# A change to a kernel

A Trainium2 kernel in raw Bass. Each change is traced through the code before it is run; then its result is given, and at the end why.

## The inputs

The reference program's inputs, by name, type and shape:

~~~text
r_dense: float32 [512, 13]
r_indices: int32 [26, 512]
L0_rec_emb_tables: float32 [26, 12500, 128]
L0_rec_bw0: float32 [13, 512]
L0_rec_bb0: float32 [512]
L0_rec_bw1: float32 [512, 256]
L0_rec_bb1: float32 [256]
L0_rec_bw2: float32 [256, 128]
L0_rec_bb2: float32 [128]
L0_rec_tw0: float32 [479, 1024]
L0_rec_tb0: float32 [1024]
L0_rec_tw1: float32 [1024, 1024]
L0_rec_tb1: float32 [1024]
L0_rec_tw2: float32 [1024, 512]
L0_rec_tb2: float32 [512]
L0_rec_tw3: float32 [512, 256]
L0_rec_tb3: float32 [256]
L0_rec_tw4: float32 [256, 1]
L0_rec_tb4: float32 [1]
~~~

## The kernel

This version passes the check below. Lines that stand in the diff are not repeated here, as marked.

~~~python
from contextlib import ExitStack
import concourse.bass as bass
from concourse import mybir
ALU = mybir.AluOpType
ACT = mybir.ActivationFunctionType
F32 = mybir.dt.float32
F32R = mybir.dt.float32r
I32 = mybir.dt.int32
U32 = mybir.dt.uint32
# ... lines 10 to 48 stand in the diff
        def sem(name):
            return ctx.enter_context(nc.semaphore(name))
        place = [(nc.sbuf_base + 31) // 32 * 32]
        def at(name, shape, dt, offset):
            return nc.alloc_sbuf_tensor_at(name, shape, dt, offset=offset)
        def new(name, shape, dt=F32):
            size = 4
            for n in shape[1:]:
                size *= n
            offset = place[0]
            place[0] += (size + 31) // 32 * 32
            return at(name, shape, dt, offset), offset
        def parts(name, shape):
# ... lines 62 to 84 stand in the diff
        w5, _ = new("w5", [P, n4])
        b5, _ = new("b5", [P, 1])
# ... lines 87 to 100 stand in the diff
        idx_i = at("idx_i", [n_tab, B], I32, zs_at)
        idx_n = at("idx_n", [n_tab, B], F32, zs_at + 4 * B)
        idx_f = at("idx_f", [n_tab, B], F32, zs_at + 8 * B)
        early = [w3_at]
        def new_early(name, shape, dt=F32):
            size = 4
            for n in shape[1:]:
                size *= n
            early[0] += (size + 31) // 32 * 32
            return at(name, shape, dt, early[0] - (size + 31) // 32 * 32)
        bot0 = new_early("bot0", [P, U0 // P, B])
        bot1 = new_early("bot1", [P, U1 // P, B])
        bw0s = new_early("bw0s", [n_dense, U0])
        bw1s = new_early("bw1s", [P, U0 // P, U1])
        bw2s = new_early("bw2s", [P, U1 // P, emb])
        den = new_early("den", [P, CHUNKS * n_dense])
        denT = new_early("denT", [n_dense, B])
        brow = new_early("brow", [7, P])
        bcol = new_early("bcol", [P, 7])
        b0 = new_early("b0", [P, n1])
        xh = new_early("x_hi", [P, B], F32R)
        xl = new_early("x_lo", [P, B], F32R)
        assert early[0] <= w3_at + 2 * 4 * K2 * n3
        feat_ps = [ctx.enter_context(nc.psum_tensor(f"feat_ps{i}", [P, BANK], F32)) for i in range(2)]
# ... lines 125 to 130 stand in the diff
        idx_in, den_in, bias_in, bot_w_in = sem("idx_in"), sem("den_in"), sem("bias_in"), sem("bot_w_in")
        prow_in, b0_in, tail_in = sem("prow_in"), sem("b0_in"), sem("tail_in")
        w_in = [sem(f"w_in{i}") for i in range(9)]
# ... lines 134 to 164 stand in the diff
        @block.gpsimd
        def _(pool):
            pool.memset(ident[:, :], 0.0).then_inc(ident_step, 1)
# ... lines 168 to 197 stand in the diff
            sp.dma_start(brow[4:6, :], bb1.rearrange("(m p) -> m p", p=P)).then_inc(bias_in, DMA)
            sp.dma_start(brow[6:7, :], bb2.rearrange("(m p) -> m p", p=P)).then_inc(bias_in, DMA)
            sp.dma_start(bw1s[:, :, :], bw1.rearrange("(k p) n -> p k n", p=P)).then_inc(bot_w_in, DMA)
# ... lines 201 to 207 stand in the diff
            sp.dma_start(w4raw[:, :, :], tw3.rearrange("(k p) n -> p k n", p=P)).then_inc(w_in[W4], DMA)
            sp.dma_start(b1[:, :], tb1.partition_broadcast(P)).then_inc(tail_in, DMA)
            sp.dma_start(b2[:, :], tb2.partition_broadcast(P)).then_inc(tail_in, DMA)
            sp.dma_start(b3[:, :], tb3.partition_broadcast(P)).then_inc(tail_in, DMA)
            sp.dma_start(w5[:, :], tw4.rearrange("n o -> (n o)").partition_broadcast(P)).then_inc(tail_in, DMA)
            sp.dma_start(b5[:, :], tb4.partition_broadcast(P)).then_inc(tail_in, DMA)
            for c in range(CHUNKS):
                sp.wait_ge(sum_read[0], c + 1)
                sp.wait_ge(sum_read[1], c + 1)
                stage = (sums, xpart)[c % 2]
                sp.dma_start(xpart_dram[c * P * n1:(c + 1) * P * n1].rearrange("(p n) -> p n", p=P), stage[:, :]).then_inc(xp_stored[c % 2], DMA)
            w3_rows = tw2.rearrange("(k p) n -> p k n", p=P)
            for i in range(2):
                sp.dma_start(w3raw[:, 4 * i:4 * i + 4, :], w3_rows[:, 4 * i:4 * i + 4, :]).then_inc(w_in[W3A + i], DMA)
            sp.wait_ge(xp_stored[0], DMA * (CHUNKS // 2))
            sp.wait_ge(xp_stored[1], DMA * (CHUNKS // 2))
            sp.dma_start(xpart[:, :], xpart_dram[0:P * n1].rearrange("(p n) -> p n", p=P)).then_inc(xp_loaded, DMA)
            def pairs_through_dram(start, copied, stored):
                flat = gram_dram[bass.ds(start, GRAM)]
                by_row = flat[0:NF * JW * P].rearrange("(i j b) -> i j b", i=NF, j=JW)
                skewed = flat.rearrange("(i j b) -> i j b", i=NF, j=JW + 1)
                sp.wait_ge(gram_even, copied)
                sp.wait_ge(gram_odd, copied)
                sp.dma_start(by_row[:, JA:NF, :], zs[32:32 + NF, 0:NF - JA, :]).then_inc(gram_stored, DMA)
# ... lines 232 to 249 stand in the diff
                gram_at = sp.snap((c + 1) * GRAM)
                sp.wait_ge(sum_read[0], shared)
                sp.wait_ge(sum_read[1], shared)
                sp.dma_start(xpart[:, :], xpart_dram[bass.ds(xpart_at, P * n1)].rearrange("(p n) -> p n", p=P)).then_inc(xp_loaded, DMA)
                pairs_through_dram(gram_at, copied, stored)
            sp.wait_ge(prob_done, 1)
            sp.dma_start(out.rearrange("(p c) o -> p (c o)", c=CHUNKS), prob[:, :]).then_inc(out_done, DMA)
            sp.wait_ge(out_done, DMA)
        @block.scalar
        def _(act):
            def cut(i):
                act.wait_ge(w_in[i], 3 * DMA if i == W1 else DMA)
# ... lines 262 to 331 stand in the diff
        def _(dve):
# ... lines 333 to 372 stand in the diff
                dve.tensor_copy(logit[:, bass.ds(c, 1)], dotc[:, :]).then_inc(logit_done, 1)
            steps = [0]
            def link(ins):
                steps[0] += 1
                ins.then_inc(chain, 1)
                dve.wait_ge(chain, steps[0])
            dve.wait_ge(idx_in, 2 * DMA)
            link(dve.tensor_scalar(idx_n[:, :], idx_i[:, :], 0.0, float(vocab), ALU.is_lt, ALU.mult))
            link(dve.tensor_tensor(idx_f[:, :], idx_n[:, :], idx_i[:, :], ALU.add))
            link(dve.tensor_scalar(idx_n[:, :], idx_f[:, :], 0.0, float(vocab - 1), ALU.max, ALU.min))
            link(dve.tensor_scalar(idx_f[:, :], idx_n[:, :], tbase[:, 0:1], None, ALU.add))
            dve.wait_ge(early_turned, 1)
            dve.tensor_copy(rows[:, :], turn_ps[0][:, 0:CHUNKS * n_tab]).then_inc(turn_lo[0], 1)
# ... lines 386 to 399 stand in the diff
                if c >= 2:
# ... lines 401 to 459 stand in the diff
            def product(dst, left, right, first, last):
                pe.matmul(dst, left[0], right[0], start=first, stop=False)
# ... lines 462 to 554 stand in the diff
            for c in range(CHUNKS):
                t = pe.transpose(turn_ps[0][:, c * n_tab:(c + 1) * n_tab], by_chunk[:, c, :], ident[0:n_tab, 0:n_tab])
            t.then_inc(early_turned, 1)
            pe.wait_ge(den_in, DMA)
            for c in range(CHUNKS):
                t = pe.transpose(turn_ps[1][0:n_dense, c * P:(c + 1) * P], den[:, c * n_dense:(c + 1) * n_dense],
# ... lines 561 to 607 stand in the diff
def kernel(**inputs):
    import numpy as np
    import concourse.bacc as bacc
    from concourse.bass_utils import run_bass_kernel_spmd
    nc = bacc.Bacc("TRN2", target_bir_lowering=False, num_devices=1)
    arrays, args = {}, []
    def give(name, a):
        arrays[name] = a
        args.append(nc.dram_tensor(name, a.shape, mybir.dt.from_np(a.dtype), kind="ExternalInput").ap())
    for name in _INS:
        give(f"in_{name}", np.ascontiguousarray(inputs[name]))
    n_tab, vocab, emb = inputs["L0_rec_emb_tables"].shape
    give("pair_row", np.array(pair_rows(n_tab + 1, emb), np.uint32))
    give("table_base", (np.arange(n_tab, dtype=np.float32) * vocab).reshape(n_tab, 1))
    batch = inputs["r_dense"].shape[0]
    args.append(nc.dram_tensor("out_0", (batch, 1), F32, kind="ExternalOutput").ap())
    dlrm_program(nc, *args)
    r = run_bass_kernel_spmd(nc, [arrays], core_ids=[0])
    return r.results[0]["out_0"]
~~~

## The check

Each version is built for the chip and then run in the instruction-level simulator with its race detector on. The run must end, and the outputs must be finite and agree with the reference within bounds. A version can fail by a data race, a semaphore race, a deadlock, NaN or inf, wrong values, a read of memory that it has not written, or a refusal by the build. The simulator fills memory that was never written with NaN and refuses most reads of bytes that still belong to an earlier tile.

## Change 1, to the kernel above

~~~diff
--- before.py
+++ after.py
@@ -10,39 +10,29 @@
 P = 128
 BANK = 512
 GROUPS = (4, 3, 3, 3) * 2
-SLOTS = 4
 DMA = 16
 def pair_rows(n_feat, first_row):
-    table = [[first_row] * 3 for _ in range(P)]
     def row(i, j):
         a, b = min(i, j % n_feat), max(i, j % n_feat)
         return first_row + a * n_feat - a * (a + 1) // 2 + b - a - 1
-    for q in range(4):
-        for i in range(n_feat):
-            for t in range(3):
-                table[32 * q + i][t] = row(i, i + 1 + 3 * q + t)
-    for t in range(3):
-        for r in range(5):
-            table[n_feat + r][t] = row(5 * t + r, 5 * t + r + 13)
-        for r in range(4):
-            table[32 + n_feat + r][t] = row(15 + 4 * t + r, 15 + 4 * t + r + 13)
-    return table
+    near = [[row(i, i + 1 + 3 * q + t) for t in range(3)] for i in range(n_feat) for q in range(4)]
+    far = [[row(n_feat // 3 * t + r, n_feat // 3 * t + r + 13) for t in range(3)] for r in range(n_feat // 3)]
+    return near + far
 def dlrm_program(nc, dense, indices, tables, bw0, bb0, bw1, bb1, bw2, bb2,
                  tw0, tb0, tw1, tb1, tw2, tb2, tw3, tb3, tw4, tb4, pair_row, table_base, out):
     B, n_dense = dense.shape
     n_tab, vocab, emb = tables.shape
     CHUNKS = B // P
     NF = n_tab + 1
-    FS = NF + 1
     n1, n2, n3, n4 = tw0.shape[1], tw1.shape[1], tw2.shape[1], tw3.shape[1]
     U0, U1 = bw0.shape[1], bw1.shape[1]
     K1, K2, K3 = n1 // P, n2 // P, n3 // P
     NG = len(GROUPS)
     FIRST = [sum(GROUPS[:g]) for g in range(NG)]
-    SLOT0 = [sum(GROUPS[:s]) for s in range(SLOTS)]
     ZS = 16
     ZR = P // ZS
     JA = 14
+    PK = NF * (NF - 1) // 2 // 3
     JW = NF + 13
     assert (emb, NF, n1, n2, n3, n4) == (P, 27, 1024, 1024, 512, 256) and sum(GROUPS) == n_tab
     with ExitStack() as ctx:
@@ -62,23 +52,25 @@
             hi, hi_at = new(name + "_hi", shape, F32R)
             lo, lo_at = new(name + "_lo", shape, F32R)
             return hi, lo, at(name + "_raw", shape, F32, lo_at), hi_at, lo_at
-        w1h, w1l, w1raw, _, _ = parts("w1", [P, 3, n1])
+        w1h, w1l, w1raw, _, _ = parts("w1", [PK, 3, n1])
         w2h, w2l, w2raw, _, _ = parts("w2", [P, K1, n2])
         w3h, w3l, w3raw, w3_at, _ = parts("w3", [P, K2, n3])
         w4h, w4l, w4raw, _, _ = parts("w4", [P, K3, n4])
-        fh, _ = new("feat_hi", [P, P, FS], F32R)
-        fl, _ = new("feat_lo", [P, P, FS], F32R)
-        rh, _ = new("pair_hi", [P, 3, P], F32R)
-        rl, _ = new("pair_lo", [P, 3, P], F32R)
+        feat, _ = new("feat", [P, P, NF])
+        rh, _ = new("pair_hi", [PK, 3, P], F32R)
+        rl, _ = new("pair_lo", [PK, 3, P], F32R)
         rraw = rl[:, :, :].bitcast(F32)
         h1h, h1_at = new("h1_hi", [P, K1, P], F32R)
         h1l, h1l_at = new("h1_lo", [P, K1, P], F32R)
         h2h, _ = new("h2_hi", [P, K2, P], F32R)
         h2l, _ = new("h2_lo", [P, K2, P], F32R)
-        gat, _ = new("gathered", [P, sum(GROUPS[:SLOTS]), emb])
+        h3h, _ = new("h3_hi", [P, K3, P], F32R)
+        h3l, _ = new("h3_lo", [P, K3, P], F32R)
+        gat, _ = new("gathered", [P, n_tab, emb])
         zs, zs_at = new("gram", [P, JA, P])
         xpart, _ = new("xpart", [P, n1])
         sums, _ = new("sums", [P, n1])
+        sums3, _ = new("sums3", [P, n3])
         b1, _ = new("b1", [P, n2])
         b2, _ = new("b2", [P, n3])
         b3, _ = new("b3", [P, n4])
@@ -87,14 +79,12 @@
         xT, _ = new("xT", [P, B])
         ident, _ = new("ident", [P, P])
         rows, _ = new("rows", [P, CHUNKS * n_tab], U32)
-        prow, _ = new("prow", [P, 3], U32)
+        prow, _ = new("prow", [PK, 3], U32)
         tbase, _ = new("tbase", [n_tab, 1])
         dotc, _ = new("dotc", [P, 1])
         logit, _ = new("logit", [P, CHUNKS])
         prob, _ = new("prob", [P, CHUNKS])
         assert place[0] <= nc.sbuf_usable_end, place[0] - nc.sbuf_usable_end
-        h3h = at("h3_hi", [P, K3, P], F32R, h1_at)
-        h3l = at("h3_lo", [P, K3, P], F32R, h1l_at)
         w0h = at("w0_hi", [P, n1], F32R, h1_at)
         w0l = at("w0_lo", [P, n1], F32R, h1l_at)
         w0raw = at("w0_raw", [P, n1], F32, h1l_at)
@@ -125,6 +115,7 @@
         gram_ps = [ctx.enter_context(nc.psum_tensor(f"gram_ps{i}", [P, BANK], F32)) for i in range(2)]
         sum_ps = [ctx.enter_context(nc.psum_tensor(f"sum_ps{i}", [P, BANK], F32)) for i in range(2)]
         turn_ps = [ctx.enter_context(nc.psum_tensor(f"turn_ps{i}", [P, BANK], F32)) for i in range(2)]
+        early_ps = [sum_ps[0], sum_ps[1], gram_ps[0], gram_ps[1]]
         GRAM = NF * (JW + 1) * P
         gram_dram = nc.dram_tensor("gram_dram", (CHUNKS * GRAM,), F32, kind="Internal").ap()
         xpart_dram = nc.dram_tensor("xpart_dram", (CHUNKS * P * n1,), F32, kind="Internal").ap()
@@ -134,31 +125,33 @@
         w_hi, w_lo = sem("w_hi"), sem("w_lo")
         ident_step, ident_ready = sem("ident_step"), sem("ident_ready")
         chain = sem("vector_chain")
-        cleared = sem("cleared")
         early_turned, bcol_ready = sem("early_turned"), sem("bcol_ready")
-        bot_full, bot_read = sem("bot_full"), sem("bot_read")
-        x_hi, x_lo = sem("x_hi_ready"), sem("x_lo_ready")
+        bot_full = sem("bot_full")
+        bot_act, bot_dve = sem("bot_read_scalar"), sem("bot_read_vector")
+        x_hi, x_raw, x_lo = sem("x_hi_ready"), sem("x_ready"), sem("x_lo_ready")
         xp_full = sem("xp_full")
         xp_stored = [sem(f"xp_stored{i}") for i in range(2)]
         xp_loaded = sem("xp_loaded")
-        slot_loaded = [sem(f"slot_loaded{s}") for s in range(SLOTS)]
+        loaded = [sem(f"group_loaded{g}") for g in range(NG)]
         turned = sem("features_turned")
-        feat_hi, feat_lo = sem("feat_hi_ready"), sem("feat_lo_ready")
+        feat_x, feat_even, feat_odd = sem("feat_x"), sem("feat_even"), sem("feat_odd")
         gram_done = sem("gram_done")
         gram_even, gram_odd = sem("gram_even"), sem("gram_odd")
         gram_stored, pair_loaded = sem("gram_stored"), sem("pair_loaded")
         pair_hi, pair_lo = sem("pair_hi_ready"), sem("pair_lo_ready")
         sum_full = [sem(f"sum_full{i}") for i in range(2)]
+        third_full, fourth_full = sem("third_full"), sem("fourth_full")
         sum_read = [sem(f"sum_read{i}") for i in range(2)]
+        third_read, fourth_read = sem("third_read"), sem("fourth_read")
         turn_full = [sem(f"turn_full{i}") for i in range(2)]
         turn_hi = [sem(f"turn_hi{i}") for i in range(2)]
         turn_lo = [sem(f"turn_lo{i}") for i in range(2)]
         dot_done, logit_done, prob_done, out_done = (
             sem("dot_done"), sem("logit_done"), sem("prob_done"), sem("out_done"))
-        W0, W2A, W1, W3A, W4 = 0, 1, 5, 6, 8
+        W0, W1, W2A, W3A, W4 = 0, 1, 2, 6, 8
         piece = [(w0h[:, :], w0l[:, :], w0raw[:, :])]
+        piece += [(w1h[:, :, :], w1l[:, :, :], w1raw[:, :, :])]
         piece += [(w2h[:, 2 * i:2 * i + 2, :], w2l[:, 2 * i:2 * i + 2, :], w2raw[:, 2 * i:2 * i + 2, :]) for i in range(4)]
-        piece += [(w1h[:, :, :], w1l[:, :, :], w1raw[:, :, :])]
         piece += [(w3h[:, 4 * i:4 * i + 4, :], w3l[:, 4 * i:4 * i + 4, :], w3raw[:, 4 * i:4 * i + 4, :]) for i in range(2)]
         piece += [(w4h[:, :, :], w4l[:, :, :], w4raw[:, :, :])]
         block = ctx.enter_context(nc.Block())
@@ -168,30 +161,29 @@
             pool.wait_ge(ident_step, 1)
             pool.affine_select(out=ident[:, :], in_=ident[:, :], compare_op=ALU.not_equal, fill=1.0,
                                base=0, pattern=[[-1, P]], channel_multiplier=1).then_inc(ident_ready, 1)
+            pool.wait_ge(prow_in, DMA)
+            for t in range(3):
+                pool.indirect_dma_start(
+                    out=w1raw[:, t, :], out_offset=None, in_=tw0,
+                    in_offset=bass.IndirectOffsetOnAxis(ap=prow[:, t:t + 1], axis=0),
+                ).then_inc(w_in[W1], DMA)
             pool.wait_ge(turn_lo[0], 1)
             all_rows = tables.rearrange("t v e -> (t v) e")
             for c in range(CHUNKS):
                 for g, size in enumerate(GROUPS):
-                    s, fill = g % SLOTS, NG // SLOTS * c + g // SLOTS
-                    if fill > 0:
-                        pool.wait_ge(turned, NG * c + g - SLOTS + 1)
-                    for k in range(size):
-                        col = c * n_tab + FIRST[g] + k
+                    if c > 0:
+                        pool.wait_ge(turned, NG * (c - 1) + g + 1)
+                    for k in range(FIRST[g], FIRST[g] + size):
+                        col = c * n_tab + k
                         pool.indirect_dma_start(
-                            out=gat[:, SLOT0[s] + k, :], out_offset=None, in_=all_rows,
+                            out=gat[:, k, :], out_offset=None, in_=all_rows,
                             in_offset=bass.IndirectOffsetOnAxis(ap=rows[:, col:col + 1], axis=0),
-                        ).then_inc(slot_loaded[s], DMA)
-                if c == 0:
-                    pool.wait_ge(prow_in, DMA)
-                    for t in range(3):
-                        pool.indirect_dma_start(
-                            out=w1raw[:, t, :], out_offset=None, in_=tw0,
-                            in_offset=bass.IndirectOffsetOnAxis(ap=prow[:, t:t + 1], axis=0),
-                        ).then_inc(w_in[W1], DMA)
+                        ).then_inc(loaded[g], DMA)
         @block.sync
         def _(sp):
             sp.dma_start(idx_i[:, :], indices).then_inc(idx_in, DMA)
             sp.dma_start(tbase[:, :], table_base).then_inc(idx_in, DMA)
+            sp.dma_start(prow[:, :], pair_row).then_inc(prow_in, DMA)
             sp.dma_start(den[:, :], dense.rearrange("(p c) k -> p (c k)", c=CHUNKS)).then_inc(den_in, DMA)
             sp.dma_start(bw0s[:, :], bw0).then_inc(bot_w_in, DMA)
             sp.dma_start(brow[0:4, :], bb0.rearrange("(m p) -> m p", p=P)).then_inc(bias_in, DMA)
@@ -201,7 +193,6 @@
             sp.dma_start(bw2s[:, :, :], bw2.rearrange("(k p) n -> p k n", p=P)).then_inc(bot_w_in, DMA)
             sp.dma_start(w0raw[:, :], tw0[0:P, :]).then_inc(w_in[W0], DMA)
             sp.dma_start(b0[:, :], tb0.partition_broadcast(P)).then_inc(b0_in, DMA)
-            sp.dma_start(prow[:, :], pair_row).then_inc(prow_in, DMA)
             w2_rows = tw1.rearrange("(k p) n -> p k n", p=P)
             for i in range(4):
                 sp.dma_start(w2raw[:, 2 * i:2 * i + 2, :], w2_rows[:, 2 * i:2 * i + 2, :]).then_inc(w_in[W2A + i], DMA)
@@ -232,18 +223,13 @@
                 sp.dma_start(by_row[0:13, 1:JA, :], zs[0:13, 1:JA, :]).then_inc(gram_stored, DMA)
                 sp.dma_start(by_row[14:NF, NF:JW, :], zs[14:NF, 0:13, :]).then_inc(gram_stored, DMA)
                 sp.wait_ge(gram_stored, stored)
-                for q in range(4):
-                    sp.dma_start(rraw[32 * q:32 * q + NF, :, :],
-                                 skewed[:, 1 + 3 * q:4 + 3 * q, :]).then_inc(pair_loaded, DMA)
-                far = skewed[:, 13, :]
-                sp.dma_start(rraw[NF:NF + 5, :, :],
-                             far[0:15, :].rearrange("(t r) b -> r t b", t=3)).then_inc(pair_loaded, DMA)
-                sp.dma_start(rraw[32 + NF:32 + NF + 4, :, :],
-                             far[15:NF, :].rearrange("(t r) b -> r t b", t=3)).then_inc(pair_loaded, DMA)
-            sp.wait_ge(cleared, 3)
+                sp.dma_start(rraw[0:4 * NF, :, :].rearrange("p t b -> p (t b)"),
+                             skewed[:, 1:13, :].rearrange("i (q t) b -> i q (t b)", q=4)).then_inc(pair_loaded, DMA)
+                sp.dma_start(rraw[4 * NF:PK, :, :],
+                             skewed[:, 13, :].rearrange("(t r) b -> r t b", t=3)).then_inc(pair_loaded, DMA)
             pairs_through_dram(0, ZR, 3 * DMA)
             with sp.Fori(0, CHUNKS - 1) as c:
-                shared = sp.snap(3 * c + CHUNKS + 1)
+                shared = sp.snap(2 * c + CHUNKS + 1)
                 copied = sp.snap(ZR * c + 2 * ZR)
                 stored = sp.snap(3 * DMA * c + 6 * DMA)
                 xpart_at = sp.snap((c + 1) * (P * n1))
@@ -262,70 +248,71 @@
                 act.activation(piece[i][0], piece[i][2], ACT.Copy).then_inc(w_hi, 1)
             def bottom_feature(c):
                 act.wait_ge(gram_done, ZR * c)
-                act.activation(fh[:, :, 0], xT[:, bass.ds(c * P, P)], ACT.Copy).then_inc(feat_hi, 1)
+                act.activation(feat[:, :, 0], xT[:, bass.ds(c * P, P)], ACT.Copy).then_inc(feat_x, 1)
             def features(c, g):
                 n = GROUPS[g]
                 act.wait_ge(turned, NG * c + g + 1)
-                act.activation(fh[:, :, 1 + FIRST[g]:1 + FIRST[g] + n],
-                               feat_ps[g % 2][:, 0:n * P].rearrange("p (f b) -> p b f", f=n),
-                               ACT.Copy).then_inc(feat_hi, 1)
+                act.activation(feat[:, :, 1 + FIRST[g]:1 + FIRST[g] + n],
+                               feat_ps[0][:, 0:n * P].rearrange("p (f b) -> p b f", f=n),
+                               ACT.Copy).then_inc(feat_even, 1)
             def gram_out(c):
                 act.wait_ge(gram_stored, 3 * DMA * c)
                 for r in range(0, ZR, 2):
                     act.wait_ge(gram_done, ZR * c + r + 1)
-                    table = gram_ps[0][0:NF, 0:ZS * FS].rearrange("p (s j) -> p j s", s=ZS)
+                    table = gram_ps[0][0:NF, 0:ZS * NF].rearrange("p (s j) -> p j s", s=ZS)
                     act.activation(zs[0:NF, 0:JA, r * ZS:(r + 1) * ZS], table[:, 0:JA, :],
                                    ACT.Copy).then_inc(gram_even, 1)
                     act.activation(zs[32:32 + NF, 0:NF - JA, r * ZS:(r + 1) * ZS], table[:, JA:NF, :],
                                    ACT.Copy).then_inc(gram_even, 1)
             def pairs(c):
-                act.wait_ge(pair_loaded, 6 * DMA * (c + 1))
+                act.wait_ge(pair_loaded, 2 * DMA * (c + 1))
                 act.activation(rh[:, :, :], rraw[:, :, :], ACT.Copy).then_inc(pair_hi, 1)
             def relu_hi(dst, half, count):
                 act.wait_ge(turn_full[half], count)
                 act.activation(dst, turn_ps[half][:, :].rearrange("p (k b) -> p k b", b=P),
                                ACT.Relu).then_inc(turn_hi[half], 1)
+            def bottom_relu(n, dst):
+                act.wait_ge(bot_full, n + 1)
+                act.activation(dst, early_ps[n % 4][:, :], ACT.Relu, bias=bcol[:, n:n + 1]).then_inc(bot_act, 1)
             act.wait_ge(bcol_ready, 1)
-            for n in range(7):
-                act.wait_ge(bot_full, n + 1)
-                dst = bot0[:, n, :] if n < 4 else bot1[:, n - 4, :] if n < 6 else xT[:, :]
-                act.activation(dst, sum_ps[n % 2][:, :], ACT.Relu, bias=bcol[:, n:n + 1]).then_inc(bot_read, 1)
-            act.wait_ge(bot_read, 7)
-            act.activation(xh[:, :], xT[:, :], ACT.Copy).then_inc(x_hi, 1)
+            bottom_relu(0, bot0[:, 0, :])
+            bottom_relu(2, bot0[:, 2, :])
             cut(W0)
-            act.wait_ge(cleared, 3)
-            act.activation(fh[:, :, 0], xT[:, 0:P], ACT.Copy).then_inc(feat_hi, 1)
-            for g in range(NG):
-                features(0, g)
-                if 2 <= g < 6:
-                    cut(W2A + g - 2)
+            cut(W1)
+            bottom_relu(4, bot1[:, 0, :])
+            features(0, 0)
+            cut(W2A)
+            act.wait_ge(bot_full, 7)
+            act.activation(xh[:, :], early_ps[2][:, :], ACT.Relu, bias=bcol[:, 6:7]).then_inc(x_hi, 1)
+            features(0, 2)
+            act.wait_ge(x_raw, 1)
+            act.activation(feat[:, :, 0], xT[:, 0:P], ACT.Copy).then_inc(feat_x, 1)
+            cut(W2A + 1)
+            features(0, 4)
+            cut(W2A + 2)
+            cut(W2A + 3)
+            features(0, 6)
             gram_out(0)
-            for i in (W1, W3A, W3A + 1, W4):
+            for i in (W3A, W3A + 1, W4):
                 cut(i)
             pairs(0)
+            relu_hi(h1h[:, 0:4, :], 0, 1)
+            relu_hi(h1h[:, 4:8, :], 1, 1)
+            def second_out(c):
+                relu_hi(h2h[:, 0:4, :], 0, 2 * c + 2)
+                relu_hi(h2h[:, 4:8, :], 1, 3 * c + 2)
             with act.Fori(0, CHUNKS - 1) as c:
                 bottom_feature(c + 1)
-                features(c + 1, 0)
-                features(c + 1, 1)
-                relu_hi(h1h[:, 0:4, :], 0, 3 * c + 1)
-                features(c + 1, 2)
-                features(c + 1, 3)
-                relu_hi(h1h[:, 4:8, :], 1, 2 * c + 1)
-                features(c + 1, 4)
-                features(c + 1, 5)
-                relu_hi(h2h[:, 0:4, :], 0, 3 * c + 2)
-                features(c + 1, 6)
-                features(c + 1, 7)
-                relu_hi(h2h[:, 4:8, :], 1, 2 * c + 2)
+                for g in range(0, NG, 2):
+                    features(c + 1, g)
                 gram_out(c + 1)
-                relu_hi(h3h[:, :, :], 0, 3 * c + 3)
+                second_out(c)
                 pairs(c + 1)
-            c = CHUNKS - 1
-            relu_hi(h1h[:, 0:4, :], 0, 3 * c + 1)
-            relu_hi(h1h[:, 4:8, :], 1, 2 * c + 1)
-            relu_hi(h2h[:, 0:4, :], 0, 3 * c + 2)
-            relu_hi(h2h[:, 4:8, :], 1, 2 * c + 2)
-            relu_hi(h3h[:, :, :], 0, 3 * c + 3)
+                relu_hi(h3h[:, :, :], 1, 3 * c + 3)
+                relu_hi(h1h[:, 0:4, :], 0, 2 * c + 3)
+                relu_hi(h1h[:, 4:8, :], 1, 3 * c + 4)
+            second_out(CHUNKS - 1)
+            relu_hi(h3h[:, :, :], 1, 3 * CHUNKS)
             act.wait_ge(logit_done, CHUNKS)
             act.activation(prob[:, :], logit[:, :], ACT.Sigmoid, bias=b5[:, 0:1]).then_inc(prob_done, 1)
         @block.vector
@@ -333,40 +320,39 @@
             def cut(i):
                 dve.wait_ge(w_hi, i + 1)
                 dve.tensor_tensor(piece[i][1], piece[i][2], piece[i][0].bitcast(F32), ALU.subtract).then_inc(w_lo, 1)
-            def bottom_feature(c):
-                dve.wait_ge(feat_hi, (NG + 1) * c + 1)
-                dve.tensor_tensor(fl[:, :, 0], xT[:, bass.ds(c * P, P)], fh[:, :, 0].bitcast(F32),
-                                  ALU.subtract).then_inc(feat_lo, 1)
             def features(c, g):
                 n = GROUPS[g]
-                dve.wait_ge(feat_hi, (NG + 1) * c + g + 2)
-                cols = slice(1 + FIRST[g], 1 + FIRST[g] + n)
-                dve.tensor_tensor(fl[:, :, cols], feat_ps[g % 2][:, 0:n * P].rearrange("p (f b) -> p b f", f=n),
-                                  fh[:, :, cols].bitcast(F32), ALU.subtract).then_inc(feat_lo, 1)
+                dve.wait_ge(turned, NG * c + g + 1)
+                dve.tensor_copy(feat[:, :, 1 + FIRST[g]:1 + FIRST[g] + n],
+                                feat_ps[1][:, 0:n * P].rearrange("p (f b) -> p b f", f=n)).then_inc(feat_odd, 1)
             def gram_out(c):
                 dve.wait_ge(gram_stored, 3 * DMA * c)
                 for r in range(1, ZR, 2):
                     dve.wait_ge(gram_done, ZR * c + r + 1)
-                    table = gram_ps[1][0:NF, 0:ZS * FS].rearrange("p (s j) -> p j s", s=ZS)
+                    table = gram_ps[1][0:NF, 0:ZS * NF].rearrange("p (s j) -> p j s", s=ZS)
                     dve.tensor_copy(zs[0:NF, 0:JA, r * ZS:(r + 1) * ZS], table[:, 0:JA, :]).then_inc(gram_odd, 1)
                     dve.tensor_copy(zs[32:32 + NF, 0:NF - JA, r * ZS:(r + 1) * ZS],
                                     table[:, JA:NF, :]).then_inc(gram_odd, 1)
             def pairs(c):
                 dve.wait_ge(pair_hi, c + 1)
                 dve.tensor_tensor(rl[:, :, :], rraw[:, :, :], rh[:, :, :].bitcast(F32), ALU.subtract).then_inc(pair_lo, 1)
-            def add_bias(half, count, width, bias):
+            def add_bias(half, count, bias):
                 dve.wait_ge(sum_full[half], count)
-                dve.tensor_tensor(sums[:, half * BANK:half * BANK + width], sum_ps[half][:, 0:width], bias,
+                dve.tensor_tensor(sums[:, half * BANK:(half + 1) * BANK], sum_ps[half][:, :], bias,
                                   ALU.add).then_inc(sum_read[half], 1)
             def relu_lo(dst, hi, half, count):
                 dve.wait_ge(turn_hi[half], count)
                 dve.scalar_tensor_tensor(out=dst, in0=turn_ps[half][:, :].rearrange("p (k b) -> p k b", b=P),
                                          scalar=0.0, in1=hi.bitcast(F32), op0=ALU.max,
                                          op1=ALU.subtract).then_inc(turn_lo[half], 1)
+            def third_sums(c):
+                dve.wait_ge(third_full, c + 1)
+                dve.tensor_tensor(sums3[:, :], gram_ps[0][:, :], b2[:, :], ALU.add).then_inc(third_read, 1)
             def last_layer(c):
-                add_bias(1, 3 * c + 3, n4, b3[:, :])
-                dve.wait_ge(sum_read[1], CHUNKS + 3 * c + 3)
-                dve.scalar_tensor_tensor(out=sums[:, BANK + n4:BANK + 2 * n4], in0=sums[:, BANK:BANK + n4], scalar=0.0,
+                dve.wait_ge(fourth_full, c + 1)
+                dve.tensor_tensor(sums3[:, 0:n4], gram_ps[1][:, 0:n4], b3[:, :], ALU.add).then_inc(fourth_read, 1)
+                dve.wait_ge(fourth_read, c + 1)
+                dve.scalar_tensor_tensor(out=sums3[:, n4:2 * n4], in0=sums3[:, 0:n4], scalar=0.0,
                                          in1=w5[:, :], op0=ALU.max, op1=ALU.mult,
                                          accum_out=dotc[:, :]).then_inc(dot_done, 1)
                 dve.wait_ge(dot_done, c + 1)
@@ -386,14 +372,22 @@
             dve.wait_ge(early_turned, 2)
             dve.tensor_copy(denT[:, :], turn_ps[1][0:n_dense, :]).then_inc(turn_lo[1], 1)
             dve.wait_ge(early_turned, 3)
-            dve.tensor_copy(bcol[:, :], gram_ps[0][:, 0:7]).then_inc(bcol_ready, 1)
-            dve.memset(fh[:, :, NF].bitcast(F32), 0.0).then_inc(cleared, 1)
-            dve.memset(fl[:, :, NF].bitcast(F32), 0.0).then_inc(cleared, 1)
-            dve.memset(rraw[:, :, :], 0.0).then_inc(cleared, 1)
+            dve.tensor_copy(bcol[:, :], feat_ps[0][:, 0:7]).then_inc(bcol_ready, 1)
+            dve.wait_ge(bcol_ready, 1)
+            def bottom_relu(n, dst):
+                dve.wait_ge(bot_full, n + 1)
+                return dve.tensor_scalar(dst, early_ps[n % 4][:, :], bcol[:, n:n + 1], 0.0, ALU.add, ALU.max)
+            bottom_relu(1, bot0[:, 1, :]).then_inc(bot_dve, 1)
+            bottom_relu(3, bot0[:, 3, :]).then_inc(bot_dve, 1)
+            cut(W0)
+            cut(W1)
+            bottom_relu(5, bot1[:, 1, :]).then_inc(bot_dve, 1)
+            features(0, 1)
+            cut(W2A)
             dve.wait_ge(x_hi, 1)
+            bottom_relu(6, xT[:, :]).then_inc(x_raw, 1)
+            dve.wait_ge(x_raw, 1)
             dve.tensor_tensor(xl[:, :], xT[:, :], xh[:, :].bitcast(F32), ALU.subtract).then_inc(x_lo, 1)
-            cut(W0)
-            bottom_feature(0)
             dve.wait_ge(b0_in, DMA)
             def share(c):
                 stage = (sums, xpart)[c % 2]
@@ -401,59 +395,52 @@
                     dve.wait_ge(xp_stored[c % 2], DMA * (c // 2))
                 for half in range(2):
                     dve.wait_ge(xp_full, 2 * c + half + 1)
-                    dve.tensor_tensor(stage[:, half * BANK:(half + 1) * BANK], sum_ps[half][:, :],
+                    dve.tensor_tensor(stage[:, half * BANK:(half + 1) * BANK], early_ps[(2 * c + half) % 4][:, :],
                                       b0[:, half * BANK:(half + 1) * BANK], ALU.add).then_inc(sum_read[half], 1)
-            features(0, 0)
             share(0)
-            features(0, 1)
+            features(0, 3)
             share(1)
-            features(0, 2)
+            cut(W2A + 1)
+            features(0, 5)
             share(2)
             share(3)
-            for g in range(3, NG):
-                cut(W2A + g - 3) if g < 7 else None
-                features(0, g)
+            cut(W2A + 2)
+            features(0, 7)
             gram_out(0)
-            for i in (W1, W3A, W3A + 1, W4):
+            for i in (W2A + 3, W3A, W3A + 1, W4):
                 cut(i)
             pairs(0)
             dve.wait_ge(tail_in, 5 * DMA)
+            def first_sums(c):
+                dve.wait_ge(xp_loaded, DMA * (c + 1))
+                add_bias(0, 2 * c + 1, xpart[:, 0:BANK])
+            first_sums(0)
+            add_bias(1, 1, xpart[:, BANK:2 * BANK])
+            relu_lo(h1l[:, 0:4, :], h1h[:, 0:4, :], 0, 1)
+            relu_lo(h1l[:, 4:8, :], h1h[:, 4:8, :], 1, 1)
+            def second_out(c):
+                relu_lo(h2l[:, 0:4, :], h2h[:, 0:4, :], 0, 2 * c + 2)
+                add_bias(1, 2 * c + 2, b1[:, BANK:2 * BANK])
+                relu_lo(h2l[:, 4:8, :], h2h[:, 4:8, :], 1, 3 * c + 2)
             with dve.Fori(0, CHUNKS - 1) as c:
-                bottom_feature(c + 1)
-                features(c + 1, 0)
-                features(c + 1, 1)
-                dve.wait_ge(xp_loaded, DMA * (c + 1))
-                add_bias(0, 3 * c + 1, BANK, xpart[:, 0:BANK])
-                relu_lo(h1l[:, 0:4, :], h1h[:, 0:4, :], 0, 3 * c + 1)
-                add_bias(1, 3 * c + 1, BANK, xpart[:, BANK:2 * BANK])
-                features(c + 1, 2)
-                features(c + 1, 3)
-                relu_lo(h1l[:, 4:8, :], h1h[:, 4:8, :], 1, 2 * c + 1)
-                features(c + 1, 4)
-                add_bias(0, 3 * c + 2, BANK, b1[:, 0:BANK])
-                features(c + 1, 5)
-                relu_lo(h2l[:, 0:4, :], h2h[:, 0:4, :], 0, 3 * c + 2)
-                add_bias(1, 3 * c + 2, BANK, b1[:, BANK:2 * BANK])
-                features(c + 1, 6)
-                features(c + 1, 7)
-                relu_lo(h2l[:, 4:8, :], h2h[:, 4:8, :], 1, 2 * c + 2)
+                for g in range(1, NG, 2):
+                    features(c + 1, g)
+                add_bias(0, 2 * c + 2, b1[:, 0:BANK])
                 gram_out(c + 1)
-                add_bias(0, 3 * c + 3, BANK, b2[:, :])
-                relu_lo(h3l[:, :, :], h3h[:, :, :], 0, 3 * c + 3)
+                second_out(c)
                 pairs(c + 1)
+                third_sums(c)
+                first_sums(c + 1)
+                relu_lo(h3l[:, :, :], h3h[:, :, :], 1, 3 * c + 3)
+                add_bias(1, 2 * c + 3, xpart[:, BANK:2 * BANK])
+                relu_lo(h1l[:, 0:4, :], h1h[:, 0:4, :], 0, 2 * c + 3)
                 last_layer(c)
+                relu_lo(h1l[:, 4:8, :], h1h[:, 4:8, :], 1, 3 * c + 4)
             c = CHUNKS - 1
-            dve.wait_ge(xp_loaded, DMA * (c + 1))
-            add_bias(0, 3 * c + 1, BANK, xpart[:, 0:BANK])
-            relu_lo(h1l[:, 0:4, :], h1h[:, 0:4, :], 0, 3 * c + 1)
-            add_bias(1, 3 * c + 1, BANK, xpart[:, BANK:2 * BANK])
-            relu_lo(h1l[:, 4:8, :], h1h[:, 4:8, :], 1, 2 * c + 1)
-            add_bias(0, 3 * c + 2, BANK, b1[:, 0:BANK])
-            relu_lo(h2l[:, 0:4, :], h2h[:, 0:4, :], 0, 3 * c + 2)
-            add_bias(1, 3 * c + 2, BANK, b1[:, BANK:2 * BANK])
-            relu_lo(h2l[:, 4:8, :], h2h[:, 4:8, :], 1, 2 * c + 2)
-            add_bias(0, 3 * c + 3, BANK, b2[:, :])
-            relu_lo(h3l[:, :, :], h3h[:, :, :], 0, 3 * c + 3)
+            add_bias(0, 2 * c + 2, b1[:, 0:BANK])
+            second_out(c)
+            third_sums(c)
+            relu_lo(h3l[:, :, :], h3h[:, :, :], 1, 3 * c + 3)
             last_layer(c)
         @block.tensor
         def _(pe):
@@ -462,93 +449,88 @@
                 pe.matmul(dst, left[0], right[1], start=False, stop=False)
                 return pe.matmul(dst, left[1], right[0], start=False, stop=last)
             def features(c, g):
-                s = g % SLOTS
                 n = GROUPS[g]
-                pe.wait_ge(slot_loaded[s], DMA * n * (NG // SLOTS * c + g // SLOTS + 1))
-                if not (isinstance(c, int) and c == 0 and g < 2):
-                    pe.wait_ge(feat_lo, (NG + 1) * c + g)
+                pe.wait_ge(loaded[g], DMA * n * (c + 1))
+                if g % 2 == 0:
+                    pe.wait_ge(feat_even, NG // 2 * c + g // 2)
+                else:
+                    pe.wait_ge(feat_odd, NG // 2 * c + g // 2)
                 for k in range(n):
-                    t = pe.transpose(feat_ps[g % 2][:, k * P:(k + 1) * P], gat[:, SLOT0[s] + k, :], ident[:, :])
+                    t = pe.transpose(feat_ps[g % 2][:, k * P:(k + 1) * P], gat[:, FIRST[g] + k, :], ident[:, :])
                 t.then_inc(turned, 1)
             def gram(c):
-                pe.wait_ge(feat_lo, (NG + 1) * (c + 1))
+                pe.wait_ge(feat_x, c + 1)
+                pe.wait_ge(feat_even, NG // 2 * (c + 1))
+                pe.wait_ge(feat_odd, NG // 2 * (c + 1))
                 for r in range(ZR):
                     if r % 2 == 0:
                         pe.wait_ge(gram_even, 2 * (ZR // 2 * c + r // 2))
                     else:
                         pe.wait_ge(gram_odd, 2 * (ZR // 2 * c + r // 2))
                     for s in range(ZS):
-                        b = r * ZS + s
-                        m = product(gram_ps[r % 2][0:NF, s * FS:(s + 1) * FS], (fh[:, b, 0:NF], fl[:, b, 0:NF]),
-                                    (fh[:, b, :], fl[:, b, :]), True, True)
+                        sample = feat[:, r * ZS + s, :]
+                        m = pe.matmul(gram_ps[r % 2][0:NF, s * NF:(s + 1) * NF], sample, sample, start=True, stop=True)
                     m.then_inc(gram_done, 1)
-            def first_layer(half, tiles):
-                cols = slice(half * BANK, (half + 1) * BANK)
-                for t in tiles:
-                    m = product(sum_ps[half][:, :], (rh[:, t, :], rl[:, t, :]), (w1h[:, t, cols], w1l[:, t, cols]),
-                                t == 0, t == 2)
-                if t == 2:
+            def layer(dst, h, w, cols, tiles, count):
+                for k in tiles:
+                    m = product(dst, (h[0][:, k, :], h[1][:, k, :]), (w[0][:, k, cols], w[1][:, k, cols]),
+                                k == 0, k == count - 1)
+                return m
+            halves = [slice(0, BANK), slice(BANK, 2 * BANK)]
+            def first_layer(half):
+                layer(sum_ps[half][:, :], (rh, rl), (w1h, w1l), halves[half], range(3), 3).then_inc(sum_full[half], 1)
+            def second_layer(half, tiles):
+                m = layer(sum_ps[half][:, :], (h1h, h1l), (w2h, w2l), halves[half], tiles, K1)
+                if K1 - 1 in tiles:
                     m.then_inc(sum_full[half], 1)
-            def second_layer(half, tiles):
-                cols = slice(half * BANK, (half + 1) * BANK)
-                for k in tiles:
-                    m = product(sum_ps[half][:, :], (h1h[:, k, :], h1l[:, k, :]), (w2h[:, k, cols], w2l[:, k, cols]),
-                                k == 0, k == K1 - 1)
-                if k == K1 - 1:
-                    m.then_inc(sum_full[half], 1)
-            def turn(half, summed, copied):
-                pe.wait_ge(sum_read[half], CHUNKS + summed)
-                pe.wait_ge(turn_lo[half], 1 + copied)
+            def turn(half, src, uses):
+                pe.wait_ge(turn_lo[half], 1 + uses)
                 for k in range(4):
-                    at_ = half * BANK + k * P
-                    t = pe.transpose(turn_ps[half][:, k * P:(k + 1) * P], sums[:, at_:at_ + P], ident[:, :])
+                    t = pe.transpose(turn_ps[half][:, k * P:(k + 1) * P], src[:, k * P:(k + 1) * P], ident[:, :])
                 t.then_inc(turn_full[half], 1)
-            def mlp_front(c, nxt):
+            def first_and_last(c, before):
+                pe.wait_ge(pair_lo, c + 1)
+                first_layer(0)
+                if before is not None:
+                    pe.wait_ge(third_read, before + 1)
+                    turn(1, sums3[:, :], 3 * before + 2)
+                first_layer(1)
+                pe.wait_ge(sum_read[0], CHUNKS + 2 * c + 1)
+                turn(0, sums[:, 0:BANK], 2 * c)
+                if before is not None:
+                    fourth_layer(before)
+                pe.wait_ge(sum_read[1], CHUNKS + 2 * c + 1)
+                turn(1, sums[:, BANK:2 * BANK], 3 * c)
+            def fourth_layer(c):
+                pe.wait_ge(turn_lo[1], 1 + 3 * c + 3)
+                layer(gram_ps[1][:, 0:n4], (h3h, h3l), (w4h, w4l), slice(0, n4), range(K3), K3).then_inc(fourth_full, 1)
+            def second_and_third(c, nxt):
+                pe.wait_ge(turn_lo[0], 1 + 2 * c + 1)
+                second_layer(0, range(4))
                 if nxt is not None:
-                    features(nxt, 0)
-                    features(nxt, 1)
-                pe.wait_ge(pair_lo, c + 1)
-                pe.wait_ge(sum_read[0], CHUNKS + 3 * c)
-                first_layer(0, range(3))
-                pe.wait_ge(sum_read[1], CHUNKS + 3 * c)
-                first_layer(1, range(2))
-                turn(0, 3 * c + 1, 3 * c)
-                first_layer(1, range(2, 3))
-                if nxt is not None:
-                    features(nxt, 2)
-                    features(nxt, 3)
-                pe.wait_ge(turn_lo[0], 3 * c + 2)
-                second_layer(0, range(4))
-                turn(1, 3 * c + 1, 2 * c)
-                second_layer(1, range(4))
-                if nxt is not None:
-                    features(nxt, 4)
-                pe.wait_ge(turn_lo[1], 2 * c + 2)
+                    for g in range(NG):
+                        features(nxt, g)
+                pe.wait_ge(turn_lo[1], 1 + 3 * c + 1)
                 second_layer(0, range(4, 8))
                 if nxt is not None:
-                    features(nxt, 5)
-                second_layer(1, range(4, 6))
-                turn(0, 3 * c + 2, 3 * c + 1)
-                second_layer(1, range(6, 8))
-                if nxt is not None:
-                    features(nxt, 6)
-                    features(nxt, 7)
-                turn(1, 3 * c + 2, 2 * c + 1)
-            def mlp_back(c):
-                pe.wait_ge(turn_lo[0], 3 * c + 3)
-                for k in range(K2):
-                    if k == 4:
-                        pe.wait_ge(turn_lo[1], 2 * c + 3)
-                    m = product(sum_ps[0][:, :], (h2h[:, k, :], h2l[:, k, :]), (w3h[:, k, :], w3l[:, k, :]),
-                                k == 0, k == K2 - 1)
-                m.then_inc(sum_full[0], 1)
-                turn(0, 3 * c + 3, 3 * c + 2)
-                pe.wait_ge(turn_lo[0], 3 * c + 4)
-                pe.wait_ge(sum_read[1], CHUNKS + 3 * c + 2)
-                for k in range(K3):
-                    m = product(sum_ps[1][:, 0:n4], (h3h[:, k, :], h3l[:, k, :]), (w4h[:, k, :], w4l[:, k, :]),
-                                k == 0, k == K3 - 1)
-                m.then_inc(sum_full[1], 1)
+                    gram(nxt)
+                    pe.wait_ge(sum_read[0], CHUNKS + 2 * c + 2)
+                    turn(0, sums[:, 0:BANK], 2 * c + 1)
+                    second_layer(1, range(8))
+                else:
+                    second_layer(1, range(4))
+                    pe.wait_ge(sum_read[0], CHUNKS + 2 * c + 2)
+                    turn(0, sums[:, 0:BANK], 2 * c + 1)
+                    second_layer(1, range(4, 8))
+                pe.wait_ge(gram_even, ZR * (c + 1 if nxt is None else c + 2))
+                pe.wait_ge(turn_lo[0], 1 + 2 * c + 2)
+                third = (gram_ps[0][:, :], (h2h, h2l), (w3h, w3l), slice(0, n3))
+                layer(*third, range(1), K2)
+                pe.wait_ge(sum_read[1], CHUNKS + 2 * c + 2)
+                turn(1, sums[:, BANK:2 * BANK], 3 * c + 1)
+                layer(*third, range(1, 4), K2)
+                pe.wait_ge(turn_lo[1], 1 + 3 * c + 2)
+                layer(*third, range(4, 8), K2).then_inc(third_full, 1)
             pe.wait_ge(ident_ready, 1)
             pe.wait_ge(chain, 4)
             by_chunk = idx_f[:, :].rearrange("f (p c) -> f c p", c=CHUNKS)
@@ -561,47 +543,53 @@
                                  ident[:, :])
             t.then_inc(early_turned, 1)
             pe.wait_ge(bias_in, 3 * DMA)
-            pe.transpose(gram_ps[0][:, 0:7], brow[:, :], ident[0:7, 0:7]).then_inc(early_turned, 1)
+            pe.transpose(feat_ps[0][:, 0:7], brow[:, :], ident[0:7, 0:7]).then_inc(early_turned, 1)
             pe.wait_ge(turn_lo[1], 1)
             pe.wait_ge(bot_w_in, 3 * DMA)
-            for n in range(7):
-                if n >= 2:
-                    pe.wait_ge(bot_read, n - 1)
-                if n < 4:
-                    m = pe.matmul(sum_ps[n % 2][:, :], bw0s[:, n * P:(n + 1) * P], denT[:, :], start=True, stop=True)
-                elif n < 6:
-                    pe.wait_ge(bot_read, 4)
-                    for k in range(4):
-                        m = pe.matmul(sum_ps[n % 2][:, :], bw1s[:, k, (n - 4) * P:(n - 3) * P], bot0[:, k, :],
-                                      start=k == 0, stop=k == 3)
-                else:
-                    pe.wait_ge(bot_read, 6)
-                    for k in range(2):
-                        m = pe.matmul(sum_ps[n % 2][:, :], bw2s[:, k, :], bot1[:, k, :], start=k == 0, stop=k == 1)
+            for n in range(4):
+                pe.matmul(early_ps[n][:, :], bw0s[:, n * P:(n + 1) * P], denT[:, :], start=True,
+                          stop=True).then_inc(bot_full, 1)
+            pe.wait_ge(bot_act, 2)
+            pe.wait_ge(bot_dve, 2)
+            for n in range(2):
+                for k in range(4):
+                    m = pe.matmul(early_ps[n][:, :], bw1s[:, k, n * P:(n + 1) * P], bot0[:, k, :],
+                                  start=k == 0, stop=k == 3)
                 m.then_inc(bot_full, 1)
-            features(0, 0)
-            pe.wait_ge(bot_read, 7)
+                if n == 0:
+                    pe.wait_ge(bcol_ready, 1)
+                    features(0, 0)
+            features(0, 1)
+            pe.wait_ge(bot_act, 3)
+            pe.wait_ge(bot_dve, 3)
+            for k in range(2):
+                m = pe.matmul(early_ps[2][:, :], bw2s[:, k, :], bot1[:, k, :], start=k == 0, stop=k == 1)
+            m.then_inc(bot_full, 1)
+            features(0, 2)
+            pe.wait_ge(w_lo, W0 + 1)
             pe.wait_ge(x_lo, 1)
-            pe.wait_ge(w_lo, W0 + 1)
             for c in range(CHUNKS):
                 for half in range(2):
-                    if c >= 1:
-                        pe.wait_ge(sum_read[half], c)
-                    cols = slice(half * BANK, (half + 1) * BANK)
-                    product(sum_ps[half][:, :], (xh[:, c * P:(c + 1) * P], xl[:, c * P:(c + 1) * P]),
-                            (w0h[:, cols], w0l[:, cols]), True, True).then_inc(xp_full, 1)
-                if c < 2:
-                    features(0, c + 1)
-            for g in range(3, NG):
-                features(0, g)
+                    if c >= 2:
+                        pe.wait_ge(sum_read[half], c - 1)
+                    product(early_ps[(2 * c + half) % 4][:, :], (xh[:, c * P:(c + 1) * P], xl[:, c * P:(c + 1) * P]),
+                            (w0h[:, halves[half]], w0l[:, halves[half]]), True, True).then_inc(xp_full, 1)
+                if c < 3:
+                    features(0, 3 + c)
+            features(0, 6)
+            features(0, 7)
+            for half in range(2):
+                pe.wait_ge(sum_read[half], CHUNKS)
             gram(0)
             pe.wait_ge(w_lo, W4 + 1)
+            first_and_last(0, None)
             with pe.Fori(0, CHUNKS - 1) as c:
-                mlp_front(c, c + 1)
-                gram(c + 1)
-                mlp_back(c)
-            mlp_front(CHUNKS - 1, None)
-            mlp_back(CHUNKS - 1)
+                second_and_third(c, c + 1)
+                first_and_last(c + 1, c)
+            second_and_third(CHUNKS - 1, None)
+            pe.wait_ge(third_read, CHUNKS)
+            turn(1, sums3[:, :], 3 * CHUNKS - 1)
+            fourth_layer(CHUNKS - 1)
 _INS = ["r_dense", "r_indices"] + ["L0_rec_" + n for n in (
     "emb_tables", "bw0", "bb0", "bw1", "bb1", "bw2", "bb2", "tw0", "tb0", "tw1", "tb1", "tw2", "tb2",
     "tw3", "tb3", "tw4", "tb4")]
~~~

### Trace

1. Hunks in order.
   - `pair_rows` becomes `near + far`, 108 + 9 rows. `FS`, `SLOTS` and `SLOT0` go, and `PK` = 27*26/2/3 = 117.
   - `w1`, `pair_hi/lo` and `prow` take 117 partitions. One fp32 `feat` replaces `fh/fl`, `gat` holds 26 tables, and `h3h/h3l` and `sums3` get their own space.
   - `early_ps` names sum_ps0, sum_ps1, gram_ps0, gram_ps1. Semaphores are renamed or added, and `piece` is reordered.
   - Pool gathers w1 first, then waits on `turned` per group. SP moves `prow` up and uses two pair loads.
   - ACT, DVE and PE schedules are rewritten. The third layer moves to `gram_ps[0]` and the fourth to `gram_ps[1]`. The gram becomes a plain fp32 matmul.

2. Space per partition. `fh+fl` was 2*128*28*4 = 28672 and `feat` is 13824, a change of -14848. `gat` adds 13*512 = 6656, `h3` adds 4096 and `sums3` adds 2048. The net is -2048 bytes, so the assertion on `place[0]` cannot newly fail. PSUM stays at eight banks.

3. Is the pair order consistent? Near row p = 4i+q holds `row(i, i+1+3q+t)`. The load is `skewed[:, 1:13, :]` as `i (q t) b -> i q (t b)`, and skewed[i,j] is by_row[i,i+j], so p = 4i+q gets j = 1+3q+t. Far: r = 0..8, t = 0..2 gives `row(9t+r, 9t+r+13)`, matching `(t r) b -> r t b`. Columns 1 to 13 are the same elements as before. All 117 partitions are written, so losing the memset exposes nothing.

4. Is that first load legal? The destination is [108, 384] and the source [27, 4, 384]: equal element counts, unequal shapes. The SBUF side steps partitions in dim 0 only, and runs are 1536 bytes. Whether the builder accepts unequal shapes is not printed, and the Trainium skill does not say. This stays a residual risk.

5. Gram operands. `sample` is fp32 [128,27] on both sides, like the fp32 bottom matmuls. Output columns are 16*27 = 432 ≤ 512. Each has `start=True` on disjoint columns with one matmul per group, so the clearing of bits across the bank that the Trainium skill's PSUM page describes loses no partial sum.

6. Early part, with B = 512 and CHUNKS = 4. PE writes banks 0..3. ACT reads n=0,2 and DVE n=1,3. PE waits `bot_act` 2 and `bot_dve` 2, then writes n=4,5 in banks 0,1.
   - `feat_ps[0]` held the bias transpose; `pe.wait_ge(bcol_ready, 1)` precedes `features(0, 0)`.
   - n=6 goes to bank 2 after both counts reach 3. Both engines read that bank, but DVE waits `x_hi`, so there is no collision between readers.
   - DVE's own reads of `bcol` and `xT` follow `bcol_ready` and `x_raw` waits.

7. Can the early part lock? DVE `cut(W1)` needs ACT's, which needs pool's w1 gather, which needs only `prow_in` from an unguarded SP load. ACT then does n=4, `features(0,0)`, `cut(W2A)`, `x_hi`. PE has by then issued n=6 before `features(0, 2)`. DVE features(0,1) needs `turned` 2, issued before PE waits for `bot_dve` 3, and DVE's n=5 comes before it. Nothing circles.

8. The x share. c=0 uses banks 0,1, already read by n=4,5. c=1 uses 2,3; `x_lo` covers bank 2 and `bot_dve` bank 3. c=2 waits `sum_read` 1 and c=3 waits 2. PE features 3,4,5 need feat_odd 1, feat_even 2, feat_odd 2, all from earlier copies. Before `gram(0)`, `sum_read` ≥ 4 frees banks 2 and 3. Cuts run W0, W1, W2A.., W4 on both engines, matching `piece`.

9. Overlays. `w3raw` loads only after the SP loop saw `sum_read` 4 on both halves, so `xh`, `xl` and `b0` in that region are finished. `h1` over `w0` is written after `turn_full`, behind all x matmuls in PE order, which the skill says completes in program order.

10. Gather slots. Pool waits `turned` ≥ 8(c-1)+g+1, and `loaded[g]` counts one group only. PE wants 16n(c+1). The next fill starts after that wait has passed, so increments do not mix.

11. Steady loop counts, c=0. turn_lo[0] starts at 1, reaches 2 with h1 and 3 with h2. turn_lo[1] reaches 2, 3 and 4 with h1, h2 and h3. PE waits 2, then 2, then 3, `1+3c+2` = 3, then 4 for the fourth layer. `sum_read` goes 4, then 5 for first sums and 6 for second. SP's `shared` = 2c+5 = 5 means first sums are read, so `xpart` and `rraw` are free. At c=1 they shift by 2, 3 and 2; at c=2, the last loop trip, `shared` is 9, and first sums of chunk 2 give 4+2*2+1 = 9.

12. Are the gram banks safe without any PE wait on `fourth_read`? For c=1, `gram(2)` follows PE's wait turn_lo[1] ≥ 1+3+1 = 5. That increment is DVE `relu_lo(h1l[:, 4:8..], 1, 3c+4)`, placed after `last_layer(0)`, which itself waited `fourth_read`. So bank gram_ps1 is read. `gram_ps[0]` is covered by `third_read`, waited in `first_and_last`. In the other direction the third layer waits `gram_even` 8(c+2). The fourth waits h3's low part, which DVE issues after `gram_out(c+1)`, and `pair_lo` c+2 rests through SP on the whole `gram_odd` count.

13. Loop progress. PE's eight next-chunk features need only ACT and DVE copies, which stand first in those loop bodies. `add_bias(0, 2c+2)` needs sum_full[0], issued before the gram. DVE then takes gram_out, h2, pairs, third sums, first sums, h3, the second half of first sums, h1 half 0, fourth, h1 half 1. PE issues third, first half 0, turn h3, first half 1, turn h1, fourth, turn h1 half 1. Each DVE wait on another engine is met by a PE, ACT or SP step whose own waits were already served.

14. `feat` rewriting: ACT waits `gram_done` 8(c+1), and DVE passed the same count in `gram_out(c)`. `sums3` is rewritten in `last_layer` after DVE saw turn_hi[1] for h3, and by the next `third_sums` after `dot_done`. `sums` halves are rewritten only after the matching turn was consumed.

15. Tail, c=3: no gram; the third waits `gram_even` 32, already met. `turn(1, sums3, 11)` needs turn_lo[1] 12 = 1+9+2, then the fourth waits 13. The balance is exact.

16. Weighing: no fault found. The riskiest access is `gram(nxt)` writing gram_ps[1] after the fourth layer, closed by `pe.wait_ge(turn_lo[1], 1 + 3 * c + 1)` behind `last_layer`. The open doubt is the unequal DMA shapes at build. The version is expected to pass.

Verdict before the run: it passes the check (chance of passing: 80 in 100).

### Result

The version passed the check.

## Why change 1 passed

A near version failed with a data race:

~~~text
PsumBankConflict: PSUM bank conflict (core 0): Activation READ(gram_ps0) and the earlier DVE READ(gram_ps0) both use PSUM bank 2, partitions 0-31, and nothing orders them: the earlier instruction is DVE instruction #15 and engine Activation is only synchronized with DVE instructions through #12.
[cut]
~~~

From that version to this one:

~~~diff
--- before.py
+++ after.py
@@ -385,7 +385,7 @@
             features(0, 1)
             cut(W2A)
+            dve.wait_ge(x_hi, 1)
             bottom_relu(6, xT[:, :]).then_inc(x_raw, 1)
             dve.wait_ge(x_raw, 1)
-            dve.wait_ge(x_hi, 1)
             dve.tensor_tensor(xl[:, :], xT[:, :], xh[:, :].bitcast(F32), ALU.subtract).then_inc(x_lo, 1)
             dve.wait_ge(b0_in, DMA)
~~~

The easiest place to break is the seventh bottom output. PE writes it to `early_ps[2]`, which is `gram_ps[0]`. ACT reads it into `xh` and DVE reads it into `xT`. Both engines are released by the same `bot_full` count of 7, so that count does not order the two reads. The line that does is `dve.wait_ge(x_hi, 1)`, which stands before `bottom_relu(6, xT[:, :])`; ACT's activation raises `x_hi`.

In the near version that wait stood after the `x_raw` wait, guarding only the subtraction that reads `xh`. The message gives two reads of gram_ps0 by DVE and Activation, in bank 2, with nothing ordering them. Counting DVE compute instructions (four linked, three copies, n=1, n=3, W0, W1, n=5, features(0,1), W2A) makes n=6 the fifteenth, matching #15. The twelfth is n=5, which ACT knows through `bot_dve` 3 and PE's `bot_full`. The differing lines only move this wait.

The rule comes from the message and from the Trainium skill's PSUM page: two engines may not touch one bank and quadrant at once, reads against reads included. The old kernel had ACT alone read that output.

On a chip. No chip run of this version is shown, and a pass in the simulator leaves that open.

The trace in hindsight. Step 6 decided it: "Both engines read that bank, but DVE waits `x_hi`". Two steps are slightly false. Step 7 says the w1 gather "needs only `prow_in`"; Pool also passes `pool.wait_ge(ident_step, 1)` first, met by its own memset, so the conclusion stands. Step 13 says the next chunk's features "need only ACT and DVE copies"; each also waits `loaded[g]` for Pool's gathers, which in turn wait only for `turned` counts of the chunk before, so that conclusion stands too. The recounted numbers hold, among them the 2048 bytes saved, 432 columns, `turn_lo[1]` of 5, 12 and 13, and `shared` of 5 and 9. Step 16 ranked `gram(nxt)` as riskiest; the near run failed at the access step 6 had closed. Step 4 left open whether the builder accepts the unequal DMA shapes; the pass settles that for the build.

To carry over. When a change lets a second engine read a PSUM result directly, check that one reader waits for the other's completion before its own read; a shared "full" count orders both after the matmul but not against each other.
